# A change to a kernel

A Trainium2 kernel in raw Bass. Each change is traced through the code before it is run; then its result is given, and at the end why.

## The inputs

The reference program's inputs, by name, type and shape:

~~~text
L0_attn_x: float32 [8, 1024, 128]
L0_attn_W: float32 [256, 128]
L0_ffn_W_r: float32 [128, 128]
L0_ffn_W_k: float32 [128, 128]
L0_ffn_W_v: float32 [128, 128]
L0_ffn_mu_r: float32 [128]
L0_ffn_mu_k: float32 [128]
L1_attn_Wz: float32 [128, 128]
L1_attn_bz: float32 [128]
L1_attn_Wx: float32 [128, 128]
L1_attn_bx: float32 [128]
L1_attn_WB: float32 [128, 16]
L1_attn_bB: float32 [16]
L1_attn_WC: float32 [128, 16]
L1_attn_bC: float32 [16]
L1_attn_Wdt: float32 [128, 128]
L1_attn_bdt: float32 [128]
L1_attn_A_log: float32 [128, 16]
L1_attn_Wout: float32 [128, 128]
L1_attn_bout: float32 [128]
L1_ffn_qweights: int32 [6, 128, 128]
L1_ffn_scales: float32 [6, 128, 8]
L1_ffn_biases: float32 [6, 128]
L1_ffn_lora_a: float32 [6, 32, 128]
L1_ffn_lora_b: float32 [6, 128, 32]
L1_ffn_ln_gamma: float32 [3, 128]
L1_ffn_ln_beta: float32 [3, 128]
~~~

## The kernel

This version passes the check below. Parts that the changes do not touch are left out, as marked.

~~~python
from contextlib import ExitStack
import concourse.bass as bass
from concourse import mybir
F32 = mybir.dt.float32
BF16 = mybir.dt.bfloat16
I32 = mybir.dt.int32
ALU = mybir.AluOpType
ACT = mybir.ActivationFunctionType
AX = mybir.AxisListType
P = 128
BATCH = 8
T = 1024
CH = T // P
HALF = 512
HC = HALF // P
N = 16
EPS = 1e-5
MASKED = -1e30
def wait(eng, sem, value):
    if not (isinstance(value, int) and value <= 0):
# ... lines 21 to 23 left out
def chunk(c):
    return slice(c * P, (c + 1) * P)
def rows_of(x, b):
    if isinstance(b, int):
        return x[:, b]
    return x[:, bass.ds(b, 1)].rearrange("p b c d -> p (b c) d")
def half(h):
    return slice(h * HALF, (h + 1) * HALF)
# ... lines 32 to 42 left out
K3 = 3 * 2 * N
def keep_on_chip(nc, ctx):
    def sb(name, shape, dt=F32):
        return ctx.enter_context(nc.sbuf_tensor(name + "_sb", shape, dt))
    keep = {"ident": sb("ident", [P, P]), "x_all": sb("x_all", [P, BATCH, CH, P])}
    for name in ("w_dt", "w_x", "w_z", "w_out"):
        keep[name] = sb(name, [P, P])
    keep.update(
        w_bc=sb("w_bc", [P, K3]), b_bc=sb("b_bc", [K3, 1]), b_dt=sb("b_dt", [P, 1]), b_x=sb("b_x", [P, 1]),
        a_neg=sb("a_neg", [P, N]),
        pick=sb("pick", [K3, 2 * N, P], BF16),
        minus_one=sb("minus_one", [K3, 2, K3], BF16),
        rows=sb("rows", [K3, 2, P], BF16), ones=sb("ones", [96, P], BF16))
# ... lines 56 to 61 left out
def project(pe, out, f, xT, w, bias, ones):
    pe.matmul(out[:, half(f)], ones[:], bias.unsqueeze(1).broadcast_to([K3, HC, P]), start=True, stop=False,
# ... lines 64 to 68 left out
def turn_tokens(pe, out, x, ident):
    for c in range(CH):
        mm = pe.transpose(out[:, chunk(c)], x[:, chunk(c)], ident[:])
    return mm
class Projections:
    def __init__(self, nc, ctx, keep):
        def sb(name, shape, dt=F32):
            return ctx.enter_context(nc.sbuf_tensor(name + "_sb", shape, dt))
        def sem(name):
            return ctx.enter_context(nc.semaphore(name))
        self.keep = keep
        self.x2T, self.mag, self.soft = sb("x2T", [P, T]), sb("mag", [P, T]), sb("soft", [P, T])
        self.dt, self.u, self.z = sb("dt", [P, 2, T]), sb("u", [P, 2, T]), sb("z", [P, 2, T])
        self.bc = sb("bc", [K3, 2, T], BF16)
# ... lines 83 to 88 left out
        self.dt_ready = sem("dt_ready")
        self.bc_raw = sem("bc_raw")
        self.bc_part = sem("bc_part")
        self.xs_ready = sem("xs_ready")
        self.u_ready = sem("u_ready")
# ... lines 94 to 99 left out
    def slot(buf, b):
        if isinstance(b, int):
            return buf[:, b % 2]
        return buf[:, bass.ds(b % 2, 1)].rearrange("p b t -> p (b t)")
    def on_tensor(self, pe, side, x2, b, n):
        keep = self.keep
        if n == 4:
            turn_tokens(pe, side, x2.rearrange("p c d -> p (c d)"), keep["ident"]).then_inc(self.x2T_ready, 1)
        elif n in (5, 6):
# ... lines 109 to 111 left out
            mm = pe.matmul(side[:, half(f)], keep["w_dt"][:], self.x2T[:, half(f)], start=True, stop=True)
            if f:
                mm.then_inc(self.dt_raw, 1)
        elif n in (7, 8):
# ... lines 116 to 118 left out
            mm = pe.matmul(side[0:K3, half(f)], keep["w_bc"][:], self.x2T[:, half(f)], start=True, stop=False,
# ... lines 120 to 122 left out
        elif n in (9, 10):
            pe.wait_ge(self.bc_part, 3 * b + n - 8)
            for f in range(2):
                mm = pe.matmul(side[0:K3, half(f)], keep["minus_one"][:, n - 9, :], self.slot(self.bc, b)[:, half(f)],
                               start=False, stop=n == 10, skip_group_check=True)
            mm.then_inc(self.bc_raw, 1)
        elif n in (11, 12):
            f = n - 11
            if f == 0:
                pe.wait_ge(self.bc_part, 3 * b + 3)
            mm = pe.matmul(side[:, half(f)], keep["w_x"][:], self.x2T[:, half(f)], start=True, stop=True)
            if f:
                mm.then_inc(self.xs_ready, 1)
        elif n in (13, 14):
            f = n - 13
            if f == 0:
                pe.wait_ge(self.u_ready, b + 1)
            mm = project(pe, side, f, self.x2T, keep["w_z"], keep["rows"][:, 0, :], keep["ones"])
            if f:
                mm.then_inc(self.z_raw, 1)
    def on_scalar(self, act, settled, side, b, n):
        keep = self.keep
        if n == 4:
            act.wait_ge(self.x2T_ready, b + 1)
            wait(act, self.z_raw, b)
            act.activation(self.x2T[:], side[:], ACT.Copy).then_inc(self.x2T_copied, 1)
        elif n == 6:
            act.wait_ge(self.dt_raw, b + 1)
            act.activation(self.mag[:], side[:], ACT.Abs, bias=keep["b_dt"][:]).then_inc(self.mag_done, 1)
            wait(act, self.a_ready, N * (b - 1))
            settle(act, settled)
            act.activation(self.slot(self.dt, b), side[:], ACT.Relu, bias=keep["b_dt"][:]).then_inc(self.mag_done, 1)
        elif n == 7:
            act.wait_ge(self.mag_done, 2 * b + 2)
            act.activation(self.soft[:], self.mag[:], ACT.Exp, scale=-1.0).then_inc(self.soft_exp, 1)
# ... lines 158 to 174 stand in the diff
            settle(act, settled)
            act.activation(self.slot(self.z, b), side[:], ACT.Sigmoid).then_inc(self.z_ready, 1)
            act.preload_act_table_set("natural_log_exp_and_others")
    def on_vector(self, dve, side, b, n):
        keep = self.keep
# ... lines 180 to 192 stand in the diff
            return ctx.enter_context(nc.sbuf_tensor(name + "_sb", shape, dt))
        def sem(name):
            return ctx.enter_context(nc.semaphore(name))
        self.keep = keep
        self.y = ctx.enter_context(nc.psum_tensor("y", [P, T], F32))
        self.side = ctx.enter_context(nc.psum_tensor("side", [P, T], F32))
        self.yz, self.yzT, self.res = sb("yz", [P, T]), sb("yzT", [P, T]), sb("res", [P, CH, P])
        self.stats, self.mv = sb("s_stats", [P, CH, 6]), sb("s_mv", [P, CH, 2])
        self.var_eps, self.rstd = sb("s_var_eps", [P, CH]), sb("s_rstd", [P, CH])
        self.minus_half = sb("s_minus_half", [P, CH])
        self.summed_y = sem("summed_y")
        self.yz_ready = keep["projections"].yz_ready
        self.yzT_ready = sem("yzT_ready")
        self.yzT_copied = sem("yzT_copied")
        self.out_ready = sem("out_ready")
        self.res_ready = sem("res_ready")
        self.summed = sem("s_summed")
        self.mv_ready = sem("s_mv_ready")
        self.veps_ready = sem("s_veps_ready")
        self.rstd_ready = sem("s_rstd_ready")
        self.x3_ready = sem("x3_ready")
    def on_tensor(self, pe, b, n):
        keep, side = self.keep, self.side
        if n == 1:
            pe.wait_ge(self.yz_ready, b + 1)
            last = isinstance(b, int) and b == BATCH - 1
            pe.wait_ge(keep["projections"].z_ready, b + (1 if last else 2))
            turn_tokens(pe, side, self.yz, keep["ident"]).then_inc(self.yzT_ready, 1)
        elif n in (2, 3):
# ... lines 222 to 224 left out
            mm = project(pe, side, f, self.yzT, keep["w_out"], keep["rows"][:, 1, :], keep["ones"])
            if f:
                mm.then_inc(self.out_ready, 1)
    def on_scalar(self, act, b, n):
        if n == 1:
            act.wait_ge(self.yzT_ready, b + 1)
            wait(act, self.out_ready, b)
            act.activation(self.yzT[:], self.side[:], ACT.Copy).then_inc(self.yzT_copied, 1)
    def on_vector(self, dve, settled, b, n):
        pr, rows = self.keep["projections"], rows_of(self.keep["x_all"], b)
        if n == 0:
            dve.wait_ge(self.summed_y, N * b + N)
            dve.wait_ge(pr.z_ready, b + 1)
            dve.tensor_tensor(self.yz[:], self.y[:], pr.slot(pr.z, b), ALU.mult).then_inc(self.yz_ready, 1)
        elif n == 4:
            dve.wait_ge(self.out_ready, b + 1)
            dve.tensor_tensor(self.res[:].rearrange("p c d -> p (c d)"), self.side[:],
                              rows.rearrange("p c d -> p (c d)"), ALU.add).then_inc(self.res_ready, 1)
# ... lines 243 to 251 left out
        elif n in (11, 13):
            dve.wait_ge(self.rstd_ready, b + 1)
            for c in range(HC * (n == 13), HC * (n == 13) + HC):
                dve.tensor_scalar(rows[:, c, :], self.res[:, c, :], self.mv[:, c, 0:1], self.rstd[:, c:c + 1],
                                  ALU.subtract, ALU.mult).then_inc(self.x3_ready, 1)
    def on_pool(self, pool, settled, b, n):
        if n == 8:
            pool.wait_ge(self.mv_ready, CH * b + CH)
            settle(pool, settled)
            pool.tensor_scalar(self.var_eps[:], self.mv[:, :, 1], 1.0, EPS, ALU.mult, ALU.add).then_inc(self.veps_ready, 1)
# ... lines 262 to 264 left out
def attention_phase(nc, d, keep):
    with ExitStack() as ctx:
        def sb(name, shape, dt=F32):
            return ctx.enter_context(nc.sbuf_tensor(name + "_sb", shape, dt))
        def ps(name, cols):
            return ctx.enter_context(nc.psum_tensor(name, [P, cols], F32))
        def sem(name):
            return ctx.enter_context(nc.semaphore(name))
        ident, x_all, pr = keep["ident"], keep["x_all"], keep["projections"]
        a_log, a_pos, pick32 = sb("a_log", [P, N]), sb("a_pos", [P, N]), sb("pick32", [K3, 2 * N])
# ... lines 275 to 277 left out
        w_key, w_val = sb("w_key", [P, P]), sb("w_val", [P, P])
        w_r, w_k, w_v = sb("w_r", [P, P]), sb("w_k", [P, P]), sb("w_v", [P, P])
        mu = sb("mu", [P, 2])
        mask32, mask, ident16 = sb("mask32", [P, P]), sb("mask", [P, P], BF16), sb("ident16", [P, P], BF16)
        minus_half = sb("a_minus_half", [P, CH])
        xin, xx = sb("xin", [P, CH, P]), sb("xx", [P, CH, P])
        xT, kT, val = sb("xT", [P, T]), sb("kT", [P, T]), sb("val", [P, CH, P])
        probs, probsT = sb("probs", [P, 2, T]), sb("probsT", [P, 2, T])
        negmax, rowsum, rinv = sb("negmax", [P, 2]), sb("rowsum", [P, CH]), sb("rinv", [P, 2])
        att, stats, mv = sb("att", [P, CH, P]), sb("stats", [P, CH, 6]), sb("mv", [P, CH, 2])
        var_eps, rstd, shift = sb("var_eps", [P, CH]), sb("rstd", [P, CH]), sb("shift", [P, CH])
        x1 = sb("x1", [P, CH, P])
        x1T, diff = sb("x1T", [P, 1 + T]), sb("diff", [P, T])
        xk, xr = sb("xk", [P, T]), sb("xr", [P, T])
        relu, kact = sb("relu", [P, T]), sb("kact", [P, T])
        gate, mixed = sb("gate", [P, T]), keep["mixed"]
        stats2, mv2 = sb("stats2", [P, CH, 6]), sb("mv2", [P, CH, 2])
        var_eps2, rstd2 = sb("var_eps2", [P, CH]), sb("rstd2", [P, CH])
        score = [ps("score0", T), ps("score1", T)]
        turn = [ps("turn0", HALF), ps("turn1", HALF)]
        pv, mix = ps("pv", HALF), ps("mix", HALF)
        weights_in = sem("weights_in")
        pool_settled, dve_settled = sem("a_pool_settled"), sem("a_dve_settled")
        minus_made = sem("minus_made")
# ... lines 302 to 308 stand in the diff
        k_ready = sem("k_ready")
        k_copied = sem("k_copied")
        v_ready = sem("v_ready")
        v_copied = sem("v_copied")
        scored = sem("scored")
        max_found = sem("max_found")
        exp_done = sem("exp_done")
        turned = sem("turned")
        even_copied = sem("even_copied")
        odd_copied = sem("odd_copied")
        pv_done = sem("pv_done")
        inverted = sem("inverted")
        combined = sem("combined")
        summed = sem("summed")
        mv_ready = sem("mv_ready")
        veps_ready = sem("veps_ready")
        rstd_ready = sem("rstd_ready")
        shift_part = sem("shift_part")
        x1_ready = sem("x1_ready")
        x1T_ready = sem("x1T_ready")
        x1T_copied = sem("x1T_copied")
        diff_ready = sem("diff_ready")
        xk_ready = sem("xk_ready")
        km_ready = sem("km_ready")
        relu_done = sem("relu_done")
        kact_ready = sem("kact_ready")
        r_ready = sem("r_ready")
        gate_ready = sem("gate_ready")
        vm_ready = sem("vm_ready")
        gated = sem("gated")
        mixed_ready = sem("mixed_ready")
        summed2 = sem("summed2")
        mv2_ready = sem("mv2_ready")
        veps2_ready = sem("veps2_ready")
        rstd2_ready = sem("rstd2_ready")
        x2_ready = sem("x2_ready")
        rows_clear = sem("rows_clear")
        later_in = sem("later_in")
        a_made = sem("a_made")
        lora = sem("lora")
        dequant = sem("dequant")
        picks = sem("picks")
# ... lines 351 to 357 stand in the diff
                     (a_log[:], d["a_log"]), (pick32[:], d["pick"]), (q[:], d["q"]), (scale[:], d["scale"]),
                     (lora_a[:], d["lora_a"]), (lora_b[:], d["lora_b"])] + [
                         (rows32[32 * r:32 * r + 1], d["rows"]) for r in range(3)] + [
# ... lines 361 to 367 stand in the diff
            for dst, src in later:
                sp.dma_start(dst, src).then_inc(later_in, 16)
# ... lines 370 to 376 stand in the diff
            pool.memset(x1T[:, 0:1], 0.0).then_inc(zero_made, 1)
            pool.memset(rows32[:], 0.0).then_inc(rows_clear, 1)
            pool.memset(f_rows32[:], 0.0).then_inc(rows_clear, 1)
# ... lines 380 to 386 stand in the diff
            def take_difference(b):
                pool.wait_ge(x1T_copied, 2 * b + 2)
                wait(pool, xk_ready, 2 * b)
                pool.tensor_tensor(diff[:], x1T[:, 1:1 + T], x1T[:, 0:T], ALU.subtract).then_inc(diff_ready, 1)
            def square(b):
                for h in range(2):
                    pool.wait_ge(relu_done, 2 * b + h + 1)
                    wait(pool, vm_ready, 2 * b)
                    pool.tensor_tensor(kact[:, half(h)], relu[:, half(h)], relu[:, half(h)],
                                       ALU.mult).then_inc(kact_ready, 1)
            def inverse_std(b, mean_var, ready, ve, made, out, done, used):
                pool.wait_ge(ready, CH * b + CH)
                settle(pool, pool_settled)
                pool.tensor_scalar(ve[:], mean_var[:, :, 1], 1.0, EPS, ALU.mult, ALU.add).then_inc(made, 1)
                pool.wait_ge(made, b + 1)
                wait(pool, used, CH * b)
                pool.tensor_tensor(out[:], ve[:], minus_half[:], ALU.pow).then_inc(done, 1)
            def normalise_x1(i):
                pool.wait_ge(rstd_ready, i + 1)
                pool.tensor_tensor(shift[:], mv[:, :, 0], rstd[:], ALU.mult).then_inc(shift_part, 1)
                pool.wait_ge(shift_part, 2 * i + 1)
                settle(pool, pool_settled)
                pool.tensor_scalar(shift[:], shift[:], -1.0, 0.0, ALU.mult, ALU.add).then_inc(shift_part, 1)
# ... lines 410 to 413 left out
                for c in range(CH):
                    pool.tensor_scalar(x1[:, c, :], att[:, c, :], rstd[:, c:c + 1], shift[:, c:c + 1],
                                       ALU.mult, ALU.add).then_inc(x1_ready, 1)
            def inverse_std2(b):
                inverse_std(b, mv2, mv2_ready, var_eps2, veps2_ready, rstd2, rstd2_ready, x2_ready)
            def iteration(i, attend, channel, older):
                if attend:
                    double(i)
                if channel:
                    take_difference(i - 1)
                if older:
                    inverse_std2(i - 2)
                if channel:
                    square(i - 1)
                if attend:
                    inverse_std(i, mv, mv_ready, var_eps, veps_ready, rstd, rstd_ready, x1_ready)
                    normalise_x1(i)
            iteration(0, True, False, False)
            iteration(1, True, True, False)
            with pool.Fori(2, BATCH) as i:
                iteration(i, True, True, True)
            iteration(BATCH, False, True, True)
# ... lines 436 to 443 stand in the diff
                    mm.then_inc(xT_ready, 1)
            def keys_values(i):
                for h in range(2):
                    pe.wait_ge(xT_copied, 2 * i + h + 1)
                    if h == 0:
                        wait(pe, exp_done, CH * i - 1)
                    pe.matmul(score[0][:, half(h)], w_key[:], xT[:, half(h)], start=True, stop=True).then_inc(k_ready, 1)
                wait(pe, exp_done, CH * i)
                for h in range(2):
                    for c in range(HC):
                        mm = pe.matmul(score[1][:, chunk(HC * h + c)], xT[:, chunk(HC * h + c)], w_val[:],
                                       start=True, stop=True)
                    mm.then_inc(v_ready, 1)
            def scores(i, q):
                if q < 2:
                    pe.wait_ge(v_copied if q else k_copied, 2 * i + 2)
                else:
                    pe.wait_ge(exp_done, CH * i + q - 1)
                s = score[q % 2]
                for lo in range(0, q * P, HALF):
                    hi = min(lo + HALF, q * P)
                    pe.matmul(s[:, lo:hi], xT[:, chunk(q)], kT[:, lo:hi], start=True, stop=True)
                pe.matmul(s[:, chunk(q)], xT[:, chunk(q)], kT[:, chunk(q)], start=True, stop=False)
                pe.matmul(s[:, chunk(q)], ident16[:], mask[:], start=False, stop=True).then_inc(scored, 1)
            def transpose_probs(i, q):
                pe.wait_ge(exp_done, CH * i + q + 1)
                for g, first, blocks in groups(q):
# ... lines 471 to 474 left out
                    for k in range(blocks):
                        mm = pe.transpose(turn[g % 2][:, chunk(k)], probs[:, q % 2, chunk(first + k)], ident[:])
# ... lines 477 to 484 left out
            def channel_piece(b, n):
                h = n % 2
                if n < 2:
# ... lines 488 to 492 left out
                    for c in range(HC):
                        mm = pe.transpose(mix[:, chunk(c)], x1[:, HC * h + c, :], ident[:])
# ... lines 495 to 497 left out
                    if h:
                        pe.wait_ge(relu_done, 2 * b + 1)
                    else:
                        pe.wait_ge(x1T_copied, 2 * b + 2)
                    pe.matmul(mix[:], w_k[:], xk[:, half(h)], start=True, stop=True).then_inc(km_ready, 1)
                elif n < 6:
                    pe.wait_ge(xk_ready, 2 * b + 2)
                    if h:
                        pe.wait_ge(gate_ready, 2 * b + 1)
                    else:
                        pe.wait_ge(relu_done, 2 * b + 2)
                    for c in range(HC):
                        mm = pe.matmul(mix[:, chunk(c)], xr[:, chunk(HC * h + c)], w_r[:], start=True, stop=True)
                    mm.then_inc(r_ready, 1)
                else:
                    pe.wait_ge(kact_ready, 2 * b + h + 1)
                    if h:
                        pe.wait_ge(gated, 2 * b + 1)
                    else:
                        pe.wait_ge(gate_ready, 2 * b + 2)
                    for c in range(HC):
                        mm = pe.matmul(mix[:, chunk(c)], kact[:, chunk(HC * h + c)], w_v[:], start=True, stop=True)
                    mm.then_inc(vm_ready, 1)
# ... lines 521 to 526 stand in the diff
                        scores(i, s)
                    if channel:
                        for n in EARLY.get(s, ()):
                            channel_piece(i - 1, n)
                    if attend and s >= 2:
                        weigh_values(i, s - 2)
                    if attend and 1 <= s <= CH:
                        transpose_probs(i, s - 1)
                    if channel:
                        for n in LATE.get(s, ()):
                            channel_piece(i - 1, n)
                    if not attend:
                        for n in PIECES.get(s, ()):
                            if n == 4:
                                pe.wait_ge(later_in, 16 * len(later))
                                pe.wait_ge(x2_ready, CH)
                                pe.wait_ge(exp_done, CH * BATCH)
                            if n == 9:
# ... lines 545 to 552 stand in the diff
                iteration(i, True, True)
            pe.wait_ge(later_in, 16 * len(later))
            pe.wait_ge(exp_done, CH * BATCH)
            for k in range(LINEARS):
                mm = pe.matmul(score[0][:, chunk(k)], lora_a[:, k, :], lora_b[:, k, :], start=True, stop=True)
            mm.then_inc(lora, 1)
            iteration(BATCH, False, True)
        @block.scalar
        def _(act):
            def channel_piece(b, n):
                h = n % 2
                if n < 2:
                    act.wait_ge(x1T_ready, 2 * b + h + 1)
                    wait(act, xk_ready, 2 * b)
                    act.activation(x1T[:, 1 + h * HALF:1 + (h + 1) * HALF], mix[:], ACT.Copy).then_inc(x1T_copied, 1)
                elif n < 4:
                    act.wait_ge(km_ready, 2 * b + h + 1)
                    wait(act, kact_ready, 2 * b)
                    act.activation(relu[:, half(h)], mix[:], ACT.Relu).then_inc(relu_done, 1)
                else:
                    act.wait_ge(r_ready, 2 * b + h + 1)
                    wait(act, mixed_ready, 2 * b)
                    act.activation(gate[:, half(h)], mix[:], ACT.Tanh, scale=0.5).then_inc(gate_ready, 1)
            def iteration(i, attend, channel):
# ... lines 577 to 584 left out
                for s in range(CH + 1):
# ... lines 586 to 589 left out
                    if attend and s < CH:
# ... lines 591 to 596 left out
                        act.activation(probs[:, s % 2, 0:(s + 1) * P], score[s % 2][:, 0:(s + 1) * P], ACT.Exp,
                                       bias=negmax[:, s % 2:s % 2 + 1],
# ... lines 599 to 621 left out
        def _(dve):
# ... lines 623 to 626 left out
            def combine(i, q):
# ... lines 628 to 631 left out
                dve.scalar_tensor_tensor(out=att[:, q, :], in0=pv[:, 0:P], scalar=rinv[:, q % 2:q % 2 + 1],
                                         in1=xx[:, q, :], op0=ALU.mult, op1=ALU.add).then_inc(combined, 1)
# ... lines 634 to 646 left out
            def mix_inputs(b, second):
# ... lines 648 to 650 left out
                dve.scalar_tensor_tensor(out=out[:], in0=diff[:], scalar=mu[:, m:m + 1], in1=x1T[:, 0:T],
                                         op0=ALU.mult, op1=ALU.add).then_inc(xk_ready, 1)
            def apply_gate(b, h):
                dve.wait_ge(gate_ready, 2 * b + h + 1)
                dve.wait_ge(vm_ready, 2 * b + h + 1)
                dve.scalar_tensor_tensor(out=gate[:, half(h)], in0=gate[:, half(h)], scalar=1.0, in1=mix[:],
                                         op0=ALU.add, op1=ALU.mult).then_inc(gated, 1)
            def add_x1(b, h):
                dve.wait_ge(gated, 2 * b + h + 1)
                cs = slice(HC * h, HC * h + HC)
                dve.scalar_tensor_tensor(out=mixed[:, cs, :].rearrange("p c d -> p (c d)"), in0=gate[:, half(h)],
                                         scalar=0.5, in1=x1[:, cs, :].rearrange("p c d -> p (c d)"),
                                         op0=ALU.mult, op1=ALU.add).then_inc(mixed_ready, 1)
            def sum_up2(b, cs):
                dve.wait_ge(mixed_ready, 2 * b + 2)
                for c in cs:
                    dve.bn_stats(stats2[:, c, :], mixed[:, c, :]).then_inc(summed2, 1)
            def aggregate(b, sums, done, out, ready):
                dve.wait_ge(done, CH * b + CH)
# ... lines 670 to 672 left out
            def normalise_x2(b, cs):
                dve.wait_ge(rstd2_ready, b + 1)
                out = x_all[:, b] if isinstance(b, int) else \
                    x_all[:, bass.ds(b, 1)].rearrange("p b c d -> p (b c) d")
                for c in cs:
                    dve.tensor_scalar(out[:, c, :], mixed[:, c, :], mv2[:, c, 0:1], rstd2[:, c:c + 1],
                                      ALU.subtract, ALU.mult).then_inc(x2_ready, 1)
            def split_rows(rows, rows32, done):
                dve.tensor_copy(rows[:], rows32[:]).then_inc(rows_made, 1)
                dve.wait_ge(rows_made, done + 1)
                dve.tensor_tensor(rows32[:], rows32[:], rows[:], ALU.subtract).then_inc(rows_made, 1)
                dve.wait_ge(rows_made, done + 2)
                dve.tensor_copy(rows[32:64], rows32[32:64]).then_inc(rows_made, 1)
                dve.tensor_copy(rows[64:96], rows32[64:96]).then_inc(rows_made, 1)
                dve.wait_ge(rows_made, done + 4)
                dve.tensor_tensor(rows[64:96], rows32[64:96], rows[64:96], ALU.subtract).then_inc(rows_made, 1)
            def later_weights(second):
                minus_one, pick, w = keep["minus_one"], keep["pick"], keep["w"]
                if not second:
                    dve.wait_ge(later_in, 16 * len(later))
                    dve.tensor_scalar(w[:], q[:], 1.0 / 7.5, -1.0, ALU.mult, ALU.add).then_inc(dequant, 1)
# ... lines 694 to 696 left out
                    dve.tensor_tensor(w[:], w[:], scale[:], ALU.mult).then_inc(dequant, 1)
                    dve.wait_ge(picks, 2)
                    dve.tensor_scalar(minus_one[:, 0, :], ident[0:K3, 0:K3], -1.0, None, ALU.mult).then_inc(picks, 1)
                    dve.tensor_scalar(minus_one[0:32, 1, :], ident[0:32, 0:K3], -1.0, None, ALU.mult).then_inc(picks, 1)
                    split_rows(keep["rows"], rows32, 0)
                else:
# ... lines 703 to 705 left out
                    dve.tensor_tensor(flat_w, score[0][:, 0:LINEARS * P], flat_w, ALU.add).then_inc(dequant, 1)
                    dve.wait_ge(a_made, 1)
                    dve.tensor_scalar(keep["a_neg"][:], a_pos[:], -1.0, None, ALU.mult).then_inc(picks, 1)
                    split_rows(keep["f_rows"], f_rows32, 5)
                    for r in range(2):
                        dve.tensor_copy(pick[:, N * r:N * r + N, :],
                                        pick32[:, N * r:N * r + N].unsqueeze(2).broadcast_to([K3, N, P])
                                        ).then_inc(picks, 1)
            def iteration(i, attend, channel, older):
# ... lines 715 to 728 left out
                        if 1 <= s <= CH:
                            copy_odd(i, s - 1)
                        if s >= 2:
                            sum_up(i, s - 2)
                    if older and s < 3:
                        sum_up2(b - 1, THIRDS[s])
                    if older and s == 3:
                        aggregate(b - 1, stats2, summed2, mv2, mv2_ready)
                    if older and 5 <= s < 8:
                        normalise_x2(b - 1, THIRDS[s - 5])
                    if channel and s in (4, 5):
                        mix_inputs(b, s == 5)
                    if channel and s == 8:
                        apply_gate(b, 0)
                        add_x1(b, 0)
                    if not attend and s in (0, 7):
                        later_weights(s == 7)
                    if not attend:
                        for n in DVE_PIECES.get(s, ()):
                            pr.on_vector(dve, score[1], 0, n)
                if attend:
                    aggregate(i, stats, summed, mv, mv_ready)
# ... lines 751 to 756 stand in the diff
            iteration(0, True, False, False)
            iteration(1, True, True, False)
            with dve.Fori(2, BATCH) as i:
                iteration(i, True, True, True)
            iteration(BATCH, False, True, True)
def at(i, n):
    return i + n // N, n % N
def step_count(i, n):
    return N * i + n
def ssm_phase(nc, d, keep):
    with ExitStack() as ctx:
        def sb(name, shape, dt=F32):
            return ctx.enter_context(nc.sbuf_tensor(name + "_sb", shape, dt))
        def ps(name, cols):
            return ctx.enter_context(nc.psum_tensor(name, [P, cols], F32))
        def sem(name):
            return ctx.enter_context(nc.semaphore(name))
        ident, x_all = keep["ident"], keep["x_all"]
        DEEP = 4
        LEAD = 4
        a_neg, pick, pr, out = keep["a_neg"], keep["pick"], keep["projections"], keep["output"]
        side, y, summed_y, res_ready = out.side, out.y, out.summed_y, out.res_ready
        mixed = keep["mixed"]
        dt, u, z, bc, slot = pr.dt, pr.u, pr.z, pr.bc, pr.slot
        x2T_ready, dt_ready, bc_part, u_ready, z_ready = pr.x2T_ready, pr.dt_ready, pr.bc_part, pr.u_ready, pr.z_ready
# ... lines 782 to 803 left out
        def _(sp):
            sp.dma_start(x2[:], rows_of(x_all, 1)).then_inc(x2_in, 16)
            sp.wait_ge(l_x2_ready, CH)
            with sp.Fori(2, BATCH) as i:
                wait(sp, x2T_ready, i)
                sp.dma_start(x2[:], rows_of(x_all, i)).then_inc(x2_in, 16)
        @block.gpsimd
        def _(pool):
            def scale_b(i, n):
                g = step_count(*at(i, n))
                b = at(i, n)[0]
                if at(i, n)[1] == 0:
                    pool.wait_ge(u_ready, b + 1)
# ... lines 817 to 819 left out
                pool.tensor_tensor(xb[:, n % DEEP, :], slot(u, b), bn[:, n % DEEP, :], ALU.mult).then_inc(xb_ready, 1)
            def inverse_std_x2():
                pool.wait_ge(l_mv_ready, CH)
                pool.tensor_scalar(l_var_eps[:], l_mv[:, :, 1], 1.0, EPS, ALU.mult, ALU.add).then_inc(l_veps_ready, 1)
# ... lines 824 to 843 left out
        def _(pe):
            def spread_b(i, n):
                b, k = at(i, n)
                g = step_count(b, k)
                if k == 0:
                    pe.wait_ge(bc_part, 3 * b + 3)
                wait(pe, b_copied, g)
                for f in range(2):
                    mm = pe.matmul(b_bank[:, half(f)], pick[:, k, :], slot(bc, b)[:, half(f)], start=True, stop=True)
                mm.then_inc(b_ready, 1)
            def spread_c(i, n):
                wait(pe, hc_ready, step_count(i, n))
                for f in range(2):
                    mm = pe.matmul(c_bank[:, half(f)], pick[:, N + n, :], slot(bc, i)[:, half(f)], start=True, stop=True)
                mm.then_inc(c_ready, 1)
            def sum_states(i, n):
                b, k = at(i, n)
                g = step_count(b, k)
                pe.wait_ge(hc_ready, g + 1)
                if k == 0:
                    wait(pe, yz_ready, b)
                for c in range(CH):
                    mm = pe.matmul(y[:, chunk(c)], hc[:, k % 2, chunk(c)], ident[:], is_transpose=True,
                                   start=k == 0 and c % HC == 0, stop=k == N - 1, skip_group_check=True)
                mm.then_inc(summed_y, 1)
# ... lines 869 to 877 stand in the diff
                    if more:
                        if n == 4:
                            wait(pe, x2_in, 16 * (i + 1))
                            wait(pe, res_ready, i)
                            wait(pe, z_ready, i + 1)
                        pr.on_tensor(pe, side, x2[:], i + 1, n)
            for n in range(LEAD):
                spread_b(0, n)
            iteration(0, False, True)
            iteration(1, True, True)
            with pe.Fori(2, BATCH - 1) as i:
                iteration(i, True, True)
            iteration(BATCH - 1, True, False)
            sum_states(BATCH - 1, N - 1)
        @block.scalar
        def _(act):
            def copy_b(i, n):
                g = step_count(*at(i, n))
                act.wait_ge(b_ready, g + 1)
                wait(act, xb_ready, g - DEEP + 1)
                act.activation(bn[:, n % DEEP, :], b_bank[:], ACT.Copy).then_inc(b_copied, 1)
            def decay(i, n):
                b, k = at(i, n)
                g = step_count(b, k)
                if k == 0:
                    act.wait_ge(dt_ready, b + 1)
                wait(act, scanned, g - DEEP + 1)
                settle(act, act_settled)
                act.activation(a[:, n % DEEP, :], slot(dt, b), ACT.Exp, scale=a_neg[:, k:k + 1]).then_inc(a_ready, 1)
            def iteration(i, done, more):
                for n in range(N):
# ... lines 909 to 912 left out
                    if more:
                        pr.on_scalar(act, act_settled, side, i + 1, n)
                    if done:
# ... lines 916 to 927 left out
        def _(dve):
            def scan_state(i, n):
# ... lines 930 to 934 left out
                dve.tensor_tensor_scan(h[:, n % 4, :], a[:, n % DEEP, :], xb[:, n % DEEP, :], 0.0, ALU.mult,
                                       ALU.add).then_inc(scanned, 1)
            def times_c(i, n):
# ... lines 938 to 941 left out
                dve.tensor_tensor(hc[:, n % 2, :], h[:, n % 4, :], c_bank[:], ALU.mult).then_inc(hc_ready, 1)
            def normalise_x2(n):
# ... lines 944 to 950 left out
                elif n in (11, 13):
                    dve.wait_ge(l_rstd_ready, 1)
                    for c in range(HC * (n == 13), HC * (n == 13) + HC):
                        dve.tensor_scalar(x_all[:, BATCH - 1, c, :], mixed[:, c, :], l_mv[:, c, 0:1], l_rstd[:, c:c + 1],
                                          ALU.subtract, ALU.mult).then_inc(l_x2_ready, 1)
            def iteration(i, done, more):
                for n in range(N):
# ... lines 958 to 960 left out
                    if more:
                        pr.on_vector(dve, side, i + 1, n)
                    if done:
# ... lines 964 to 972 left out
def ffn_phase(nc, d, keep):
    LANES = 4
    ON_ACT = 2
    ON_DVE = HC - ON_ACT
    PAIRS = BATCH // 2
    with ExitStack() as ctx:
        def sb(name, shape, dt=F32):
            return ctx.enter_context(nc.sbuf_tensor(name + "_sb", shape, dt))
        def ps(name, cols):
            return ctx.enter_context(nc.psum_tensor(name, [P, cols], F32))
        def sem(name):
            return ctx.enter_context(nc.semaphore(name))
        ident, x_all = keep["ident"], keep["x_all"]
# ... lines 986 to 1000 left out
        lin = [ps("lin0", HALF), ps("lin1", HALF), output.side[:, half(0)], output.side[:, half(1)]]
# ... lines 1002 to 1027 left out
        def batches(j):
            if isinstance(j, int):
                return x_all[:, 2 * j:2 * j + 2]
            return x_all[:, bass.ds(2 * j, 2)]
# ... lines 1032 to 1044 left out
        def entering(j, n):
            return lane_rows(0, n) if isinstance(j, int) and j == 0 else h_in[n]
# ... lines 1047 to 1050 left out
        def _(sp):
            def load(j):
                for n in range(LANES):
                    sp.dma_start(h_in[n][:], lane_rows(j, n)).then_inc(h_loaded, 16)
            def store(j, n):
                sp.wait_ge(out_ready, HC * (LANES * j + n + 1))
                dst = out_dram[j:j + 1] if isinstance(j, int) else out_dram[bass.ds(j, 1)]
                sp.dma_start(dst[:, n // 2, n % 2].rearrange("j p c d -> (j p) c d"), out[n][:]).then_inc(stored, 16)
            def pair(j, more):
                for n in range(LANES):
                    store(j - 1, n)
                    if more and n == 1:
                        sp.wait_ge(res_ready, count(j, 0, LANES - 1))
                        load(j + 1)
            load(1)
            sp.wait_ge(output.x3_ready, CH * BATCH)
            with sp.Fori(1, PAIRS - 1) as j:
# ... lines 1068 to 1071 left out
            sp.wait_ge(stored, 16 * LANES * PAIRS)
        @block.gpsimd
        def _(pool):
            pool.memset(minus_half[:], -0.5).then_inc(pool_const, 1)
            pool.wait_ge(pool_const, 1)
            def inverse_std(j, k, n):
# ... lines 1078 to 1080 left out
                pool.tensor_scalar(var_eps[n][:], mv[n][:, :, 1], 1.0, EPS, ALU.mult, ALU.add).then_inc(veps_ready, 1)
# ... lines 1082 to 1084 left out
                pool.tensor_tensor(shift[n][:], mv[n][:, ON_DVE:, 0], rstd[n][:, ON_DVE:], ALU.mult).then_inc(shift_part, 1)
                pool.wait_ge(shift_part, 2 * c - 1)
                settle(pool, pool_settled)
                pool.tensor_scalar(shift[n][:], shift[n][:], -1.0, 0.0, ALU.mult, ALU.add).then_inc(shift_part, 1)
            def add_x3(j, n):
                pool.wait_ge(res_ready, count(j, 1, n))
                settle(pool, pool_settled)
                pool.tensor_tensor(hx[n][:], h_b[n][:], lane_rows(j, n), ALU.add).then_inc(hx_ready, 1)
            def inverse_std2(j, n):
# ... lines 1094 to 1096 left out
                pool.tensor_scalar(var_eps2[n][:], mv2[n][:, :, 1], 1.0, EPS, ALU.mult,
                                   ALU.add).then_inc(veps2_ready, 1)
# ... lines 1099 to 1120 left out
        def _(pe):
# ... lines 1122 to 1126 left out
            def bias(n, i):
                pe.matmul(lin[n][:], ones[:], rows[:, i, :].unsqueeze(1).broadcast_to([96, HC, P]), start=True,
                          stop=False, skip_group_check=True)
            def turn_normed(j, k, n):
                pe.wait_ge(normed, ON_DVE * count(j, k, n))
                pe.wait_ge(act_normed, ON_ACT * count(j, k, n))
                for c in range(HC):
                    mm = pe.transpose(turn[n][:, chunk(c)], yn[n][:, c, :], ident[:])
                mm.then_inc(ynT_ready, 1)
            def turn_h(j, k, n):
# ... lines 1137 to 1141 left out
                for c in range(HC):
                    mm = pe.transpose(turn[n][:, chunk(c)], h[:, c, :], ident[:])
                mm.then_inc(hT_ready, 1)
            def second_bias(j, k, n):
                bias(n, 2 * k + 1)
            def first_bias(j, k, n):
                wait(pe, res_ready, count(j, k - 1, n))
                bias(n, 2 * k)
# ... lines 1150 to 1180 left out
        def _(act):
            def activate(j, k, n):
                act.wait_ge(ynT_ready, count(j, k, n))
                act.activation(gT[n][:], turn[n][:], ACT.Gelu, bias=beta[:, k:k + 1],
                               scale=gamma[:, k:k + 1]).then_inc(gelu_done, 1)
            def normalise(j, k, n):
# ... lines 1187 to 1189 left out
                for s in range(ON_DVE, HC):
                    act.activation(yn[n][:, s, :], lin[n][:, chunk(s)], ACT.Identity,
                                   bias=shift[n][:, s - ON_DVE:s - ON_DVE + 1],
# ... lines 1193 to 1217 left out
        def _(dve):
# ... lines 1219 to 1224 left out
            def aggregate(c, sums, done, out, ready):
                dve.wait_ge(done, HC * c)
# ... lines 1227 to 1229 left out
            def normalise(j, k, n):
                dve.wait_ge(rstd_ready, count(j, k, n))
                for s in range(ON_DVE):
                    dve.tensor_scalar(yn[n][:, s, :], lin[n][:, chunk(s)], mv[n][:, s, 0:1], rstd[n][:, s:s + 1],
                                      ALU.subtract, ALU.mult).then_inc(normed, 1)
            def add_h(j, k, n):
# ... lines 1236 to 1240 left out
                dve.tensor_tensor(flat((h_a, h_b, fin)[k][n]), lin[n][:], flat((entering(j, n), h_a[n], hx[n])[k]),
                                  ALU.add).then_inc(res_ready, 1)
# ... lines 1243 to 1247 left out
            def last_normalise(j, n):
                dve.wait_ge(rstd2_ready, LANES * j + n + 1)
                wait(dve, stored, 16 * LANES * j)
                for s in range(HC):
                    dve.tensor_scalar(out[n][:, s, :], fin[n][:, s, :], mv2[n][:, s, 0:1], rstd2[n][:, s:s + 1],
                                      ALU.subtract, ALU.mult).then_inc(out_ready, 1)
# ... lines 1254 to 1289 left out
        keep = keep_on_chip(nc, ctx)
# ... lines 1291 to 1294 left out
def lay_out(np, inputs):
    tr = np.ascontiguousarray
    w = inputs["L0_attn_W"]
    return {
        "L0_attn_x": tr(inputs["L0_attn_x"]),
        "ident": np.eye(P, dtype=np.float32),
        "mask": np.triu(np.full((P, P), MASKED, np.float32), 1),
        "w_key": tr(w[:P].T), "w_val": tr(w[P:].T),
# ... lines 1303 to 1306 left out
        "b_bc": tr(np.concatenate([inputs["L1_attn_bB"], inputs["L1_attn_bC"]] * 3)[:, None]),
        "b_dt": tr(inputs["L1_attn_bdt"][:, None]), "b_x": tr(inputs["L1_attn_bx"][:, None]),
# ... lines 1309 to 1331 left out
~~~

## The check

Each version is built for the chip and then run in the instruction-level simulator with its race detector on. The run must end, and the outputs must be finite and agree with the reference within bounds. A version can fail by a data race, a semaphore race, a deadlock, NaN or inf, wrong values, a read of memory that it has not written, or a refusal by the build. The simulator fills memory that was never written with NaN and refuses most reads of bytes that still belong to an earlier tile. The race detector takes semaphore waits and drains, with what follows from them, as order. Queue order serves between TensorE's matmuls and transposes, except in the row-tile case below; on another engine it does not order a compute instruction's write after an earlier compute instruction's read, whatever the distance. It also counts as data races, when nothing orders them, two engines on one PSUM bank and 32-partition quadrant, reads included; two matmuls from different row tiles of one tiling mode into one bank and quadrant; and two Pool instructions in which different Q7 cores both read or both write the same 16 partitions, the cores being counted from each operand's start partition. A wait on an engine's compute instruction covers its earlier compute instructions. Most reads of SBUF or PSUM bytes last written under another tensor's name are refused, padding included.

## Change 1, to the kernel above

~~~diff
--- before.py
+++ after.py
@@ -158,17 +158,20 @@
         if n == 8:
             act.wait_ge(self.bc_raw, 3 * b + 1)
             settle(act, settled)
-            act.activation(self.slot(self.bc, b), side[0:K3, :], ACT.Identity, bias=keep["b_bc"][:]).then_inc(self.bc_part, 1)
+            act.activation(self.slot(self.bc, b), side[0:K3, :], ACT.Identity,
+                           bias=keep["b_bc"][:]).then_inc(self.bc_part, 1)
             act.wait_ge(self.soft_exp, b + 1)
             act.activation(self.mag[:], self.soft[:], ACT.Ln, bias=1.0).then_inc(self.soft_ln, 1)
         elif n == 9:
             act.wait_ge(self.bc_raw, 3 * b + 2)
             settle(act, settled)
-            act.activation(self.slot(self.bc, b)[0:64], side[0:64, :], ACT.Identity, bias=keep["b_bc"][0:64]).then_inc(self.bc_part, 1)
+            act.activation(self.slot(self.bc, b)[0:64], side[0:64, :], ACT.Identity,
+                           bias=keep["b_bc"][0:64]).then_inc(self.bc_part, 1)
         elif n == 10:
             act.wait_ge(self.bc_raw, 3 * b + 3)
             settle(act, settled)
-            act.activation(self.slot(self.bc, b)[0:32], side[0:32, :], ACT.Identity, bias=keep["b_bc"][0:32]).then_inc(self.bc_part, 1)
+            act.activation(self.slot(self.bc, b)[0:32], side[0:32, :], ACT.Identity,
+                           bias=keep["b_bc"][0:32]).then_inc(self.bc_part, 1)
         elif n == 14:
             act.wait_ge(self.z_raw, b + 1)
             wait(act, self.yz_ready, b - 1)
@@ -180,13 +183,14 @@
         if n == 10:
             dve.wait_ge(self.soft_ln, b + 1)
             dve.wait_ge(self.mag_done, 2 * b + 2)
-            dve.tensor_tensor(self.slot(self.dt, b), self.slot(self.dt, b), self.mag[:], ALU.add).then_inc(self.dt_ready, 1)
+            dve.tensor_tensor(self.slot(self.dt, b), self.slot(self.dt, b), self.mag[:],
+                              ALU.add).then_inc(self.dt_ready, 1)
         elif n == 12:
             dve.wait_ge(self.dt_ready, b + 1)
             dve.wait_ge(self.xs_ready, b + 1)
             wait(dve, self.xb_ready, N * (b - 1))
-            dve.scalar_tensor_tensor(out=self.slot(self.u, b), in0=side[:], scalar=keep["b_x"][:], in1=self.slot(self.dt, b), op0=ALU.add,
-                                     op1=ALU.mult).then_inc(self.u_ready, 1)
+            dve.scalar_tensor_tensor(out=self.slot(self.u, b), in0=side[:], scalar=keep["b_x"][:],
+                                     in1=self.slot(self.dt, b), op0=ALU.add, op1=ALU.mult).then_inc(self.u_ready, 1)
 class Output:
     def __init__(self, nc, ctx, keep):
         def sb(name, shape, dt=F32):
@@ -302,7 +306,8 @@
         act_settled = sem("a_act_settled")
         zero_made = sem("zero_made")
         consts = sem("consts")
-        x_in = sem("x_in")
+        ident_in = sem("ident_in")
+        x_in = [sem("x_in0"), sem("x_in1")]
         xx_made = sem("xx_made")
         xT_ready = sem("xT_ready")
         xT_copied = sem("xT_copied")
@@ -351,7 +356,7 @@
         rows_made = sem("rows_made")
         block = ctx.enter_context(nc.Block())
         x_dram = d["L0_attn_x"].rearrange("b (c p) d -> p b c d", p=P)
-        weights = [(ident[:], d["ident"]), (w_key[:], d["w_key"]), (w_val[:], d["w_val"]), (mask32[:], d["mask"]),
+        weights = [(w_key[:], d["w_key"]), (w_val[:], d["w_val"]), (mask32[:], d["mask"]),
                    (w_r[:], d["w_r"]), (w_k[:], d["w_k"]), (w_v[:], d["w_v"]), (mu[:], d["mu"])]
         later = [(keep[name][:], d[name]) for name in
                  ("w_dt", "w_x", "w_z", "w_out", "w_bc", "b_bc", "b_dt", "b_x", "gamma", "beta")] + [
@@ -361,7 +366,9 @@
                              (f_rows32[32 * r:32 * r + 1], d["biases"]) for r in range(3)]
         @block.sync
         def _(sp):
-            sp.dma_start(xin[:], x_dram[:, 0]).then_inc(x_in, 16)
+            sp.dma_start(ident[:], d["ident"]).then_inc(ident_in, 16)
+            for h in range(2):
+                sp.dma_start(xin[:, HC * h:HC * h + HC, :], x_dram[:, 0, HC * h:HC * h + HC, :]).then_inc(x_in[h], 16)
             for dst, src in weights:
                 sp.dma_start(dst, src).then_inc(weights_in, 16)
             sp.wait_ge(rows_clear, 2)
@@ -370,7 +377,10 @@
             with sp.Fori(1, BATCH) as i:
                 wait(sp, xT_ready, 2 * i)
                 wait(sp, xx_made, i)
-                sp.dma_start(xin[:], x_dram[:, bass.ds(i, 1)].rearrange("p b c d -> p (b c) d")).then_inc(x_in, 16)
+                for h in range(2):
+                    cs = slice(HC * h, HC * h + HC)
+                    sp.dma_start(xin[:, cs, :], x_dram[:, bass.ds(i, 1), cs, :].rearrange("p b c d -> p (b c) d")
+                                 ).then_inc(x_in[h], 16)
         @block.gpsimd
         def _(pool):
             pool.memset(minus_half[:], -0.5).then_inc(minus_made, 1)
@@ -380,7 +390,8 @@
             pool.wait_ge(minus_made, 1)
             pool.wait_ge(zero_made, 1)
             def double(i):
-                pool.wait_ge(x_in, 16 * i + 16)
+                for h in range(2):
+                    pool.wait_ge(x_in[h], 16 * i + 16)
                 wait(pool, combined, CH * i)
                 settle(pool, pool_settled)
                 pool.tensor_scalar(xx[:], xin[:], 2.0, 0.0, ALU.mult, ALU.add).then_inc(xx_made, 1)
@@ -436,8 +447,8 @@
         @block.tensor
         def _(pe):
             def transpose_x(i):
-                pe.wait_ge(x_in, 16 * i + 16)
                 for h in range(2):
+                    pe.wait_ge(x_in[h], 16 * i + 16)
                     wait(pe, odd_copied if h else even_copied, GROUPS // 2 * i)
                     for c in range(HC):
                         mm = pe.transpose(turn[h][:, chunk(c)], xin[:, HC * h + c, :], ident[:])
@@ -521,6 +532,9 @@
             def iteration(i, attend, channel):
                 if attend:
                     transpose_x(i)
+                    if isinstance(i, int) and i == 0:
+                        pe.wait_ge(weights_in, 16 * len(weights))
+                        pe.wait_ge(consts, 2)
                     keys_values(i)
                 for s in range(CH + 2):
                     if attend and s < CH:
@@ -545,8 +559,7 @@
                                 pe.wait_ge(picks, 4)
                                 pe.wait_ge(rows_made, 5)
                             pr.on_tensor(pe, score[1], x_all[:, 0], 0, n)
-            pe.wait_ge(weights_in, 16 * len(weights))
-            pe.wait_ge(consts, 2)
+            pe.wait_ge(ident_in, 16)
             iteration(0, True, False)
             iteration(1, True, True)
             with pe.Fori(2, BATCH) as i:
@@ -751,6 +764,7 @@
                 if channel:
                     apply_gate(b, 1)
                     add_x1(b, 1)
+            dve.wait_ge(ident_in, 16)
             dve.wait_ge(weights_in, 16 * len(weights))
             dve.tensor_copy(mask[:], mask32[:]).then_inc(consts, 1)
             dve.tensor_copy(ident16[:], ident[:]).then_inc(consts, 1)
@@ -869,9 +883,11 @@
             def iteration(i, done, more):
                 for n in range(N):
                     spread_c(i, n)
+                    if n == 0 and done:
+                        sum_states(i, -1)
                     if more or n + LEAD < N:
                         spread_b(i, n + LEAD)
-                    if done or n >= 1:
+                    if n:
                         sum_states(i, n - 1)
                     if done:
                         out.on_tensor(pe, i - 1, n)
~~~

### Trace

1. Diff order.
 - `Projections.on_scalar` n 8, 9, 10 and `on_vector` n 10, 12: rewrapped calls on `bc`, `dt`, `u`.
 - Semaphore `x_in` becomes `ident_in` plus the list `x_in[0]`, `x_in[1]`.
 - `weights` loses the `ident` entry and has 7 entries.
 - SP prologue: a DMA of `ident` on `ident_in`, then two half loads of `xin`.
 - SP loop: two half loads of `xin` from `x_dram`.
 - Pool `double`: waits on both `x_in` semaphores.
 - PE `transpose_x`: waits on `x_in[h]` inside the h loop.
 - PE `iteration`: for int i == 0, the `weights_in` and `consts` waits come after `transpose_x`. The prologue waits only on `ident_in`.
 - DVE prologue: a wait on `ident_in`.
 - SSM PE `iteration`: at n == 0, `sum_states(i, -1)` precedes `spread_b`.

2. Rewrapped calls. Each keeps its operands, for example `side[0:64, :]` with `keep["b_bc"][0:64]`, and its increment. The u call still has `in1=self.slot(self.dt, b)`, ALU.add and ALU.mult. Nothing differs.

3. Are any stale uses of the old `x_in` left? The printed users are the SP prologue, the SP loop, `double` and `transpose_x`, and all of them index the list. The left-out ACT and DVE lines cannot be inspected. In the printed code `xin` is read only by PE and Pool. Two more semaphores are allocated. The printed names of this phase, together with the projection and output ones, come to about seventy; the core has 256, of which some are reserved.

4. Shapes of the halves. `x_dram` is [p, b, c, d] with 8 values of c. For the prologue, `x_dram[:, 0, 0:4, :]` is [128, 4, 128], equal to `xin[:, 0:4, :]`; h=1 takes 4:8 on both sides. In the loop, `x_dram[:, bass.ds(i, 1), cs, :]` is [128, 1, 4, 128], rearranged to [128, 4, 128]. Could the merge `(b c)` be refused? The b step is 8*128*128 = 131072 elements, while 4 times the c step of 16384 is 65536, so the merged pair is no longer evenly stepped; before, 8*16384 equalled it. The b dim has size 1, so its step carries no address. The passing `dst[:, n // 2, n % 2].rearrange("j p c d -> (j p) c d")` also merges a size-1 register-sliced dim. If p steps one token row there, that pair is uneven too, but the layout of `out_dram` is left out. This leaves a small residual doubt about the builder. The last dim is a contiguous 512-byte run, and the outer dim of 128 gives k = 16.

5. Semaphores of the halves. Could two DMAs be in flight on one of them? Prologue: `x_in[0]` goes to 16 and `x_in[1]` to 16, one DMA each. Loop i=1: SP waits `xT_ready` >= 2. The second increment comes from the h=1 transposes, issued after `x_in[0]` >= 16 and `x_in[1]` >= 16. Both loads have therefore completed before the next pair is issued. Middle, i=4: `xT_ready` >= 8 implies both at 64, and the loads take them to 80. Last, i=7: the loads reach 128, which `transpose_x(7)` awaits with 16*7+16 = 128. The full 16 per DMA is required, as the Trainium skill's DMA page demands (a semaphore of its own per in-flight transfer). No partial count can meet a wait.

6. Is `xin` overwritten too early? Readers are PE (covered by `xT_ready` >= 2i) and Pool's `double(i-1)` (covered by `xx_made` >= i). Both waits precede both halves. Pool reads all of `xin` and waits on both semaphores first. PE reads `xin[:, HC * h + c, :]` with c 0..3, exactly half h, after `x_in[h]`. The two half writes touch disjoint bytes. Closed by `wait(sp, xT_ready, 2 * i)` and `wait(sp, xx_made, i)`.

7. `ident`. Its writer is the SP DMA, and the first PE read is in `transpose_x(0)`, after `pe.wait_ge(ident_in, 16)`. DVE reads `ident[:]` into `ident16` after its own wait, and `later_weights` reads it on that same engine later. The later phases' PE reads follow the same PE wait. The name and tensor are unchanged, so ownership of the bytes holds.

8. Does `transpose_x(0)` touch anything from the other weights or `consts`? It reads `xin` and `ident` and writes `turn[0]`, `turn[1]`, one 2 KiB bank each, with no earlier user in the phase. Next, `keys_values(0)` reads `w_key` and `w_val`, now behind `weights_in` >= 112 and `consts` >= 2. `mask` and `ident16` are first read in `scores(0, 0)`, later on that queue. The other calls of `iteration` come after this one, so the int test need not repeat. Seven weight DMAs give 7*16 = 112, and `len(weights)` follows the list.

9. What order did the old early waits lend to others? `xT_ready` formerly implied the weights had landed. Its printed waiter is SP, for `xin` only; the consumer that copies `xT` reads PSUM. DVE reads `mask32` and `mu` after its own `weights_in` wait. ACT's printed channel pieces use none of the weights. Column 0 of `x1T` is ordered through Pool's `zero_made` wait and `diff_ready`, not through PE. Nothing printed depended on the removed order.

10. Can the startup deadlock? SP issues the ident, half and weight loads before its first wait, `rows_clear` >= 2, which Pool's memsets supply. DVE waits on two semaphores that only those DMAs raise, then increments `consts`. PE, after `transpose_x(0)`, waits on that. DVE's consts copies precede its iteration 0 and need nothing from PE. No cycle forms.

11. SSM move. For i=0, `done` is false: n=0 sums nothing, as before; n=1 sums state 0. For i=1, n=0: `spread_c(1, 0)` waits `hc_ready` >= 16. `sum_states(1, -1)` has `at` = (0, 15), g = 15, and waits `hc_ready` >= 16, already met. It sets `summed_y` to 16, then `spread_b(1, 4)` waits `b_copied` >= 20. For n=1..15 the `if n:` branch matches the old one. For i=7, `more` is false and `spread_b` runs while n+4 < 16; `sum_states(7, -1)` still runs once, and state 15 follows the loop. The `y` accumulation order is unchanged.

12. Lost coverage from the move: `summed_y` = 16i formerly also covered `spread_b(i, 4)`. Who might lean on that? DVE reads `y` into `yz` and never touches `b_bank`. ACT overwrites a `bc` slot only after `bc_raw`, raised by later PE instructions, so older reads are covered. ACT reads `b_bank` after `b_ready`. A `b_bank` rewrite waits `b_copied`. Any `hc` reuse needs only the sums themselves. Could DVE's read of `y` now meet PE? The next write to `y` is `sum_states(i, 0)`, which waits `yz_ready` >= i; `spread_b` writes another tensor's banks. No hang either, since the moved call's wait is already satisfied.

13. Weighing. No fault was found in the printed lines. The riskiest new access is the PE read of the `xin` halves and of `ident` before the other weights arrive; `pe.wait_ge(ident_in, 16)` and `pe.wait_ge(x_in[h], 16 * i + 16)` close it. The size-1 merge of step 4 and left-out lines that may have leaned on the old early waits carry the remaining risk. The forecast is a pass.

Verdict before the run: it passes the check (chance of passing: 90 in 100).

### Result

The version passed the check.

## Why change 1 passed

A near version failed with a semaphore race:

~~~text
SemaphoreRace: PE (I-268) waits for semaphore $124 x_in >= 16, which can be met by SP (I-53) (incremented it to 16) and also by SP (I-54) (incremented it to 32): on hardware the wait may pass after either.
~~~

From that version to this one:

~~~diff
--- before.py
+++ after.py
@@ -308,5 +308,5 @@
         consts = sem("consts")
         ident_in = sem("ident_in")
-        x_in = sem("x_in")
+        x_in = [sem("x_in0"), sem("x_in1")]
         xx_made = sem("xx_made")
         xT_ready = sem("xT_ready")
@@ -369,5 +369,5 @@
             sp.dma_start(ident[:], d["ident"]).then_inc(ident_in, 16)
             for h in range(2):
-                sp.dma_start(xin[:, HC * h:HC * h + HC, :], x_dram[:, 0, HC * h:HC * h + HC, :]).then_inc(x_in, 16)
+                sp.dma_start(xin[:, HC * h:HC * h + HC, :], x_dram[:, 0, HC * h:HC * h + HC, :]).then_inc(x_in[h], 16)
             for dst, src in weights:
                 sp.dma_start(dst, src).then_inc(weights_in, 16)
@@ -381,5 +381,5 @@
                     cs = slice(HC * h, HC * h + HC)
                     sp.dma_start(xin[:, cs, :], x_dram[:, bass.ds(i, 1), cs, :].rearrange("p b c d -> p (b c) d")
-                                 ).then_inc(x_in, 16)
+                                 ).then_inc(x_in[h], 16)
         @block.gpsimd
         def _(pool):
@@ -391,5 +391,6 @@
             pool.wait_ge(zero_made, 1)
             def double(i):
-                pool.wait_ge(x_in, 32 * i + 32)
+                for h in range(2):
+                    pool.wait_ge(x_in[h], 16 * i + 16)
                 wait(pool, combined, CH * i)
                 settle(pool, pool_settled)
@@ -448,5 +449,5 @@
             def transpose_x(i):
                 for h in range(2):
-                    pe.wait_ge(x_in, 32 * i + 16 * h + 16)
+                    pe.wait_ge(x_in[h], 16 * i + 16)
                     wait(pe, odd_copied if h else even_copied, GROUPS // 2 * i)
                     for c in range(HC):
~~~

The change splits one load of `xin` into two DMAs that are in flight together, and PE now starts on a half once that half has landed. It could most easily have broken on how that arrival is counted. `x_in = [sem("x_in0"), sem("x_in1")]`, with `.then_inc(x_in[h], 16)` and `pe.wait_ge(x_in[h], 16 * i + 16)`, keeps it right. Each semaphore has one DMA outstanding. The next pair waits for `xT_ready` >= 2i, which PE raises only after waiting on both.

The near version put both halves on one `x_in`, and PE waited for `32 * i + 16 * h + 16`, which is 16 at i=0, h=0. The message names that wait: SP (I-53) raises the count to 16 and SP (I-54) to 32, and "the wait may pass after either". PE could then transpose half 0 while part of it had not arrived. The rule is in the message. The Trainium skill's DMA page adds that completion is not FIFO per issuing engine, and that increments of two DMAs sharing a semaphore can mix, so it asks for one per in-flight slot. Pool's old wait for `32 * i + 32` needed both loads whole, and the message does not name it.

The trace in hindsight. The forecast was right. Step 5 decided it: one DMA outstanding on each `x_in[h]`, with 16, 80 and 128 recounted as correct at i = 0, 4 and 7. Step 6 closes the overwrite. Step 9 rested partly on left-out waits, as did the left-out users in step 3; step 4 left the size-1 merge `(b c)` with b step 131072 against 65536 as a doubt about the builder. The pass settles that the build accepts the merge and that the checker finds no access left unordered by the later weights wait or by the moved `sum_states(i, -1)`. Behaviour on a chip: not run.

To carry over. When one DMA is split into pieces that a consumer awaits separately, check that each piece in flight has its own semaphore, and that the next round on it is issued only after a wait has covered the last. Issue order on the same queue does not make the first 16 belong to the first piece.
